# A change to a kernel

A Trainium2 kernel in raw Bass. Each change is traced through the code before it is run; then its result is given, and at the end why.

## The inputs

The reference program's inputs, by name, type and shape:

~~~text
x: float32 [12500, 32]
src: int32 [200000]
dst: int32 [200000]
edge_attr_16: float32 [200000, 16]
edge_attr_32: float32 [200000, 32]
L0_gnn_w: float32 [4, 32, 32]
L0_gnn_fc_w: float32 [1, 64]
L0_gnn_fc_b: float32 [1]
L0_gnn_bias: float32 [32]
L1_gnn_W1: float32 [32, 16]
L1_gnn_b1: float32 [16]
L1_gnn_W2: float32 [16, 32]
L1_gnn_b2: float32 [32]
L1_gnn_W3: float32 [32, 16]
L1_gnn_b3: float32 [16]
L1_gnn_W4: float32 [16, 32]
L1_gnn_b4: float32 [32]
L2_gnn_W1: float32 [80, 56]
L2_gnn_b1: float32 [56]
L2_gnn_W2: float32 [56, 32]
L2_gnn_b2: float32 [32]
L3_gnn_g: float32 [1, 32]
~~~

## The kernel

This version passes the check below. Parts that the changes do not touch are left out, as marked.

~~~python
import concourse.bass as bass
from concourse import mybir
from contextlib import ExitStack
f32 = mybir.dt.float32
bf16 = mybir.dt.bfloat16
i32 = mybir.dt.int32
ALU = mybir.AluOpType
ACT = mybir.ActivationFunctionType
AX = mybir.AxisListType
P = 128
N, E, F, HEADS, HID = 12500, 200000, 32, 4, 16
ATTR, MID = 16, 56
NJ = 100
NP_REAL = N // NJ
T = 1600
EP_REAL = E // T
# ... lines 17 to 22 stand in the diff
MAGIC = 12582912.0
W_DS = 2 + ATTR + F
# ... lines 25 to 34 stand in the diff
    def sb(self, ctx, name, shape, dt=f32):
        self.n += 1
        return ctx.enter_context(self.nc.sbuf_tensor(f"{name}_{self.n}", shape, dt))
    def ps(self, ctx, name, shape, dt=f32):
        self.n += 1
        return ctx.enter_context(self.nc.psum_tensor(f"{name}_{self.n}", shape, dt))
    def sem(self, ctx, name):
# ... lines 42 to 48 left out
    def release(self, key):
        self.nc.clear_and_free_semaphores(self.owned.pop(key))
        self.nc.all_engine_barrier()
    def dram(self, name, shape, dt=f32):
        return self.nc.dram_tensor(name, shape, dt, kind="Internal").ap()
    def setup(self, ctx):
        nc, a = self.nc, self.a
        sb = lambda name, shape, dt=f32: self.sb(ctx, name, shape, dt)
        self.irow = sb("irow", [P, P])
        self.ipart = sb("ipart", [P, 1])
        self.inode = sb("inode", [P, NJ])
        self.irow_b = sb("irow_b", [P, P], bf16)
# ... lines 61 to 66 left out
        self.zero = sb("zero", [P, T // 2])
        self.edge = sb("edge", [P, T + 2 * CH, 2])
        self.z_x = self.dram("z_x", (E_PAD + N_PAD, W_XA))
        self.z_e = self.dram("z_e", (E_PAD + N_PAD, 2 * HEADS))
        self.z_2 = self.dram("z_2", (E_PAD + N_PAD, F))
        self.s_v = self.dram("s_v", (E_PAD + 1, W_V))
        self.s_m = self.dram("s_m", (E_PAD + 1, HEADS))
        self.s_1 = self.dram("s_1", (E_PAD + 1, HID))
# ... lines 75 to 81 stand in the diff
            @block.gpsimd
            def _(pool):
                nc.gpsimd.iota(self.irow[:], [[1, P]], base=0, channel_multiplier=0,
# ... lines 85 to 91 left out
            def _(v):
# ... lines 93 to 99 left out
                nc.vector.tensor_scalar(self.ident[:], self.irow[:], self.ipart[:, 0:1], None, ALU.is_equal)
                nc.vector.tensor_scalar(self.tri[:], self.irow[:], self.ipart[:, 0:1], None, ALU.is_gt)
                nc.vector.tensor_scalar(self.ident_b[:], self.irow[:], self.ipart[:, 0:1], None, ALU.is_equal)
# ... lines 103 to 128 stand in the diff
        with ExitStack() as c:
            H = self.sb(c, "H", [P, CH, NJ])
# ... lines 131 to 142 stand in the diff
            @block.vector
            def _(v):
                key = self.edge[:, :, which]
# ... lines 146 to 149 left out
                nc.vector.tensor_scalar(kp[:], kp[:], MAGIC, MAGIC, ALU.add, ALU.subtract)
                v.drain().then_inc(s_dig, 1)
                nc.vector.scalar_tensor_tensor(kj[:], kp[:], -float(NJ), key, ALU.mult, ALU.add)
# ... lines 153 to 164 stand in the diff
                            v.drain().then_inc(s_add, 1)
                    v.drain()
                v.wait_ge(s_mm, NIT * NS + 2)
                nc.vector.tensor_tensor(H[:], H[:], Hp[:, 1, :, 0:NJ], ALU.add)
# ... lines 169 to 175 left out
                v.drain().then_inc(s_rs, 1)
                v.wait_ge(s_pre, 1)
# ... lines 178 to 197 left out
            def _(pool):
                pool.wait_ge(s_dig, 1)
                with pool.Fori(0, NIT) as i:
                    hold(pool, s_mm, i * NS + 2, tick)
                    nc.gpsimd.tensor_copy(kbp[:], kp[:, bass.ds(i * 2 * TB, 2 * TB)]).then_inc(s_kp, 1)
# ... lines 203 to 211 stand in the diff
                pe.sem_inc(s_mm, 1)
                pe.sem_inc(s_add, 1)
                with pe.Fori(0, NIT) as i:
# ... lines 215 to 220 stand in the diff
                            mm = nc.tensor.matmul(Hp[:, s // GS, k, 0:NJ], ohp[:, s % 2, k, :], ohj[:, s % 2, k, 0:NJ],
                                                  start=(s % GS == 0 and k % 4 == 0), stop=(s % GS == GS - 1),
                                                  skip_group_check=True)
# ... lines 224 to 230 stand in the diff
            pay = self.sb(c, "pay", [P, 2, TB, W])
            pos = self.sb(c, "pos", [P, 2, TB], i32)
            kb = self.sb(c, "kb", [P, 2, 2 * TB + 2 * CH])
            ohp = self.sb(c, "ohp", [P, 4, CH, P], bf16)
            ohj = self.sb(c, "ohj", [P, 4, CH, P], bf16)
# ... lines 236 to 242 stand in the diff
            pD = self.ps(c, "pD", [P, CH, P])
            pG = self.ps(c, "pG", [P, CH, P])
            names = ("s_oh", "s_T", "s_cp", "s_S", "s_L", "s_G", "s_C", "s_D", "s_pos", "tick", "s_pre")
            s_oh, s_T, s_cp, s_S, s_L, s_G, s_C, s_D, s_pos, tick, s_prep = (self.sem(c, n) for n in names)
            s_ld = [self.sem(c, "s_ld") for _ in range(2)]
# ... lines 248 to 255 stand in the diff
            @block.vector
            def _(v):
                def onehots(s, buf):
                    for k in range(CH):
                        t = s * CH + k
# ... lines 261 to 266 stand in the diff
                v.drain().then_inc(s_prep, 1)
# ... lines 268 to 296 stand in the diff
                    nc.scalar.copy(ohTb[:, buf], pT[:])
                    nc.scalar.copy(ohT[:, buf], pT[:]).then_inc(s_cp, 1)
                for n in range(2):
                    act.wait_ge(s_T, n + 1)
# ... lines 301 to 306 stand in the diff
            def _(pe):
                def turn(buf):
# ... lines 309 to 340 left out
            def _(pool):
                with pool.Fori(0, NIT) as i:
                    for s in range(NS):
# ... lines 344 to 347 left out
                        for k in range(CH):
                            t = (s % STEPS) * CH + k
                            nc.gpsimd.indirect_dma_start(target[:, :], bass.IndirectOffsetOnAxis(pos[:, h, t:t + 1], 0),
                                                         pay[:, h, t, :], None).then_inc(s_sc[h], 16)
                for h in range(2):
                    pool.wait_ge(s_sc[h], NIT * TB * 16)
            @block.sync
# ... lines 355 to 365 stand in the diff
        a16 = a["edge_attr_16"].rearrange("(p t) f -> p t f", t=T)
        a32 = a["edge_attr_32"].rearrange("(p t) f -> p t f", t=T)
        dsv = self.ds.rearrange("(p t) w -> p t w", t=T)
        with ExitStack() as c:
            digits = [self.sb(c, n, [P, T + 2 * CH]) for n in ("kp", "kj")]
            C = self.sb(c, "C", [P, CH, NJ])
# ... lines 372 to 378 stand in the diff
                    for lo, hi in SPLITS:
# ... lines 380 to 391 stand in the diff
        with ExitStack() as c:
            prev, last, n = (self.sb(c, k, [P, 1]) for k in ("prev", "lastk", "n"))
            lt = self.sb(c, "lt", [P, T])
            pn = self.ps(c, "pn", [P, 1])
            s_a, s_b, s_n, s_m = (self.sem(c, k) for k in ("s_a", "s_b", "s_n", "s_m"))
            block = c.enter_context(nc.Block())
            @block.vector
            def _(v):
                key = self.edge[:, 0:T, 0]
# ... lines 401 to 404 left out
                v.wait_ge(s_b, 16)
# ... lines 406 to 409 left out
                v.wait_ge(s_m, 1)
                nc.vector.tensor_copy(falls[:], pn[:])
            @block.tensor
            def _(pe):
                pe.wait_ge(s_n, 1)
                nc.tensor.matmul(pn[:], self.ones[:], n[:], start=True, stop=True).then_inc(s_m, 1)
            @block.sync
            def _(sp):
# ... lines 418 to 425 stand in the diff
                    act.dma_start(pads[:, k * piece:(k + 1) * piece], self.zero[:, 0:piece]).then_inc(self.s_lay, 16)
                act.wait_ge(self.s_lay, 48)
                with nc.allow_non_contiguous_dma(reason="key columns"):
                    act.dma_start(dsv[:, :, 0:2], self.edge[:, 0:T, :]).then_inc(self.s_lay, 16)
                for lo, hi in SPLITS:
                    act.dma_start(dsv[lo:hi, :, 2:2 + ATTR], a16[lo:hi]).then_inc(self.s_lay, 16)
                    act.dma_start(dsv[lo:hi, :, 2 + ATTR:W_DS], a32[lo:hi]).then_inc(self.s_lay, 16)
# ... lines 433 to 436 left out
            def _(sp):
                sp.wait_ge(self.s_lay, 16 * 8)
    def order_tiles(self, ctx):
        return {
            "cont": self.sb(ctx, "cont", [P, T]),
# ... lines 442 to 446 left out
    def order(self, ctx, key, o=None):
        nc = self.nc
        o = o or self.order_tiles(ctx)
        with ExitStack() as c:
# ... lines 451 to 456 left out
            s_a, s_b, s_w, s_m = (self.sem(c, n_) for n_ in ("s_a", "s_b", "s_w", "s_m"))
            block = c.enter_context(nc.Block())
            @block.sync
            def _(sp):
                sp.wait_ge(s_a, 1)
                sp.dma_start(prev[1:P, :], last[0:P - 1, :]).then_inc(s_b, 16)
                sp.wait_ge(s_b, 16)
            @block.tensor
            def _(pe):
                pe.wait_ge(s_w, 1)
                nc.tensor.matmul(pw[:], wb[:], self.ident[:], start=True, stop=True).then_inc(s_m, 1)
# ... lines 468 to 474 left out
                nc.vector.tensor_tensor(o["cont"][:, 1:T], eq[:, 1:T], eq[:, 0:T - 1], ALU.is_equal)
                v.wait_ge(s_b, 16)
                nc.vector.tensor_tensor(o["cont"][:, 0:1], eq[:, 0:1], prev[:], ALU.is_equal)
# ... lines 478 to 490 left out
                nc.vector.tensor_tensor(whole[:], whole[:], o["cont"][:, 0:1], ALU.mult)
# ... lines 492 to 509 left out
            carry = self.sb(c, "carry", [P, W])
            row = self.sb(c, "row", [P, W])
# ... lines 512 to 516 left out
            def _(pe):
                for k, (lo, hi) in enumerate(groups):
                    if k:
                        pe.wait_ge(s_d, k)
                    nc.tensor.transpose(pt[0:hi - lo, :], tail[:, lo:hi], self.ident[:]).then_inc(s_t, 1)
                    pe.wait_ge(s_s, k + 1)
                    nc.tensor.transpose(pb[:, 0:hi - lo], sT[0:hi - lo, 0:P], self.ident[0:hi - lo, 0:hi - lo]).then_inc(s_b, 1)
# ... lines 524 to 541 left out
            def _(pool):
                nc.gpsimd.indirect_dma_start(row[:], None, s[:, :], bass.IndirectOffsetOnAxis(o["fix"][:, 0:1], 0)).then_inc(s_g, 16)
                pool.wait_ge(s_r, 1)
                nc.gpsimd.indirect_dma_start(s[:, :], bass.IndirectOffsetOnAxis(o["fix"][:, 0:1], 0), row[:], None).then_inc(s_o, 16)
                pool.wait_ge(s_o, 16)
# ... lines 547 to 552 left out
            def _(pool):
                for j in range(NJ):
                    nc.gpsimd.indirect_dma_start(out[:, j, :], None, s[:, :], bass.IndirectOffsetOnAxis(idx[:, j:j + 1], 0)).then_inc(s_g, 16)
                pool.wait_ge(s_g, 16 * NJ)
    def spread(self, z, idx, rows, table=None):
# ... lines 558 to 570 left out
            def _(sp):
                if table is not None:
                    sp.dma_start(table.rearrange("(p j) f -> p j f", j=NJ), rows[:]).then_inc(s_t, 16)
                    sp.wait_ge(s_t, 16)
# ... lines 575 to 580 left out
            def _(pool):
                nc.gpsimd.indirect_dma_start(out[:], None, table[:, :], bass.IndirectOffsetOnAxis(idx, 0)).then_inc(s_g, 16)
                pool.wait_ge(s_g, 16)
# ... lines 584 to 606 left out
            def _(act):
                for g in range(G):
                    act.wait_ge(s_t, g + 1)
                    if g >= 2:
                        act.wait_ge(s_m, g - 1)
                    nc.scalar.copy(xT[0:J * K, g % 2, :], pt[g % 2][0:J * K, :]).then_inc(s_c, 1)
            @block.vector
            def _(v):
                for g in range(G):
                    v.wait_ge(s_m, g + 1)
                    post(v, g, po[g % 2])
                    v.drain().then_inc(s_p, 1)
# ... lines 619 to 622 left out
            s_z, s_l = self.sem(c, "s_z"), self.sem(c, "s_l")
            block = c.enter_context(nc.Block())
            @block.vector
            def _(v):
                nc.vector.memset(wd[:], 0.0)
                v.drain().then_inc(s_z, 1)
            @block.sync
            def _(sp):
                sp.wait_ge(s_z, 1)
                for j in range(J):
                    sp.dma_start(wd[j * K:(j + 1) * K, j * M:(j + 1) * M], w).then_inc(s_l, 16)
                sp.wait_ge(s_l, 16 * J)
        return wd[0:J * K, :]
    def row_of(self, ctx, b, n, J=1):
        nc = self.nc
        t = self.sb(ctx, "bias", [P, J, n])
        with ExitStack() as c:
            s_l = self.sem(c, "s_l")
            block = c.enter_context(nc.Block())
            @block.sync
            def _(sp):
                for j in range(J):
                    sp.dma_start(t[:, j, :], b.rearrange("(o n) -> o n", o=1).to_broadcast([P, n])).then_inc(s_l, 16)
                sp.wait_ge(s_l, 16 * J)
        return t
    def norm(self, y):
        nc = self.nc
        with ExitStack() as c:
            m, q = self.sb(c, "m", [P, NJ]), self.sb(c, "q", [P, NJ])
            sq = self.sb(c, "sq", [P, NJ, F])
            s_v, s_q = self.sem(c, "s_v"), self.sem(c, "s_q")
# ... lines 654 to 656 left out
            def _(v):
# ... lines 658 to 668 left out
                v.drain().then_inc(s_v, 1)
# ... lines 670 to 674 left out
            def _(act):
                act.wait_ge(s_v, 1)
                nc.scalar.activation(q[:], q[:], ACT.Sqrt).then_inc(s_q, 1)
    def dst_order(self, ctx):
# ... lines 679 to 695 stand in the diff
    def attention(self, d, first_d):
        nc, a = self.nc, self.a
        with ExitStack() as top:
# ... lines 699 to 701 left out
            digits = [self.sb(sorting, n, [P, T + 2 * CH]) for n in ("kp", "kj")]
            C = self.sb(sorting, "C", [P, CH, NJ])
            self.csr(sorting, digits, 1, C, first_s, last_s)
            self.ss = self.dram("ss", (E_PAD, W_SS))
            xa_d = self.dram("xa_d", (N_PAD, W_XA))
            with ExitStack() as c:
# ... lines 708 to 714 left out
                with ExitStack() as cc:
                    s_l, s_u, s_d = (self.sem(cc, n) for n in ("s_l", "s_u", "s_d"))
                    block = cc.enter_context(nc.Block())
                    @block.sync
                    def _(sp):
                        sp.dma_start(w_s[:], a["L0_gnn_w"].rearrange("h f o -> f h o")).then_inc(s_l, 16)
                        sp.dma_start(fc[:], a["L0_gnn_fc_w"].to_broadcast([F, 2 * F])).then_inc(s_l, 16)
                        sp.dma_start(fcb[:], a["L0_gnn_fc_b"].rearrange("(o n) -> o n", o=1).to_broadcast([P, 1])).then_inc(s_l, 16)
                        sp.wait_ge(s_u, 1)
                        for j in range(4):
                            sp.dma_start(ud[j * F:(j + 1) * F, j * 8:(j + 1) * 8], u[:]).then_inc(s_d, 16)
                        sp.wait_ge(s_d, 64)
                    @block.vector
                    def _(v):
                        nc.vector.memset(ud[:], 0.0)
                        v.wait_ge(s_l, 48)
# ... lines 731 to 736 left out
                def post(v, g, po):
                    o = po[:].rearrange("p (j m) -> p j m", j=4)
                    nc.vector.tensor_scalar(ab[:, 4 * g:4 * g + 4, 0:HEADS], o[:, :, 0:HEADS], fcb[:, 0:1], None, ALU.add)
                    nc.vector.tensor_copy(xa[:, 4 * g:4 * g + 4, 0:HEADS], o[:, :, HEADS:2 * HEADS])
                self.dense(self.x, 4, F, 2 * HEADS, ud[:], post)
# ... lines 742 to 771 stand in the diff
            key0 = self.sb(o_ctx, "key0", [P, 1], i32)
            s = self.order_tiles(o_ctx)
            with ExitStack() as c:
                ka = self.sb(c, "ka", [P, T, 1 + HEADS])
                s_l = self.sem(c, "s_l")
                with ExitStack() as cc:
                    block = cc.enter_context(nc.Block())
                    @block.sync
                    def _(sp):
                        sp.dma_start(ka[:], ssv[:, :, 0:1 + HEADS]).then_inc(s_l, 16)
                        sp.wait_ge(s_l, 16)
                    @block.vector
                    def _(v):
                        v.wait_ge(s_l, 16)
                        nc.vector.tensor_copy(key0[:], ka[:, 0:1, 0])
                self.order(None, ka[:, :, 0], s)
                with ExitStack() as cc:
                    s_v, s_o = self.sem(cc, "s_v"), self.sem(cc, "s_o")
                    block = cc.enter_context(nc.Block())
                    @block.vector
                    def _(v):
                        for k in range(HEADS):
                            nc.vector.tensor_tensor_scan(ka[:, :, 1 + k], s["contm"][:], ka[:, :, 1 + k], -BIG, ALU.min, ALU.max)
                        v.drain().then_inc(s_v, 1)
                    @block.sync
                    def _(sp):
                        sp.wait_ge(s_v, 1)
                        sp.dma_start(self.s_m[0:E_PAD].rearrange("(p t) w -> p t w", t=T), ka[:, :, 1:1 + HEADS]).then_inc(s_o, 16)
                        sp.wait_ge(s_o, 16)
# ... lines 801 to 808 left out
                    def _(v):
                        nc.vector.tensor_tensor(mx[:], mx[:], ab[:, :, 0:HEADS], ALU.add)
                        v.drain()
                        nc.vector.scalar_tensor_tensor(ab[:, :, HEADS:], mx[:], 0.2, mx[:], ALU.mult, ALU.max)
                self.spread(self.z_e, first_s, ab, e_d)
            tail = self.sb(o_ctx, "tail", [P, W_V])
            self.attention_edges(s, tail, key0, e_d, ssv)
            self.join(s, tail, W_V, self.s_v, False)
            with ExitStack() as c:
                r = self.sb(c, "r", [P, NJ, W_V])
                self.fetch(self.s_v, last_s, r)
                self.attention_nodes(r)
    def attention_edges(self, s, tail, key0, e_d, ssv):
# ... lines 822 to 896 stand in the diff
        with ExitStack() as c:
            w = self.sb(c, "w0", [HF, F])
            y = self.sb(c, "y", [P, NJ, F])
            bias = self.row_of(c, a["L0_gnn_bias"], F)
            d0 = self.sb(c, "d0", [P, NJ, HEADS])
            with ExitStack() as cc:
                s_l = self.sem(cc, "s_l")
                block = cc.enter_context(nc.Block())
                @block.sync
                def _(sp):
                    sp.dma_start(w[:], a["L0_gnn_w"].rearrange("h f o -> (h f) o")).then_inc(s_l, 16)
                @block.vector
                def _(v):
# ... lines 910 to 919 left out
                    for k in range(HEADS):
                        at = r[:, :, k * F:(k + 1) * F]
# ... lines 922 to 929 left out
    def gather_sum(self, d, y_d, s_dram, tail):
        nc = self.nc
        sv = s_dram[0:E_PAD].rearrange("(p t) w -> p t w", t=T)
        with ExitStack() as c:
            buf = self.sb(c, "buf", [P, 2, TB, HID])
            idx = self.sb(c, "idx", [P, 2, TB], i32)
            cb = self.sb(c, "cb", [P, 2, TB])
            s_g = [self.sem(c, "s_g") for _ in range(2)]
            s_st = [self.sem(c, "s_st") for _ in range(2)]
# ... lines 939 to 942 left out
            def _(act):
                with act.Fori(0, NIT) as i:
                    for h in range(2):
                        hold(act, s_free[h], i + 1, tick)
                        nc.scalar.copy(idx[:, h, :], self.src_i[:, bass.ds((i * 2 + h) * TB, TB)]).then_inc(s_i, 1)
# ... lines 948 to 960 left out
                        nc.vector.tensor_copy(cb[:, h, :], d["cont"][:, bass.ds((i * 2 + h) * TB, TB)])
# ... lines 962 to 983 left out
            tail = self.sb(c, "tail", [P, HID])
# ... lines 985 to 1003 left out
                    def _(v):
                        nc.vector.tensor_tensor(h[:], h[:], y[:], ALU.add)
                        v.drain()
                        nc.vector.tensor_tensor(h[:], h[:], b_in[:].to_broadcast([P, NJ, HID]), ALU.add)
                        v.drain()
                        nc.vector.tensor_scalar(h[:], h[:], 0.0, None, ALU.max)
# ... lines 1010 to 1029 left out
            tail = self.sb(top, "tail", [P, F])
# ... lines 1031 to 1039 left out
                V = self.sb(c, "V", [P, 2, TB, F])
                idx = self.sb(c, "idx", [P, 2, TB], i32)
                cb = self.sb(c, "cb", [P, 2, 2, TB])
# ... lines 1043 to 1050 left out
                    s_m, s_l = self.sem(cc, "s_m"), self.sem(cc, "s_l")
                    block = cc.enter_context(nc.Block())
                    @block.vector
                    def _(v):
                        nc.vector.memset(w1[:], 0.0)
                        nc.vector.memset(b1[:], 1.0)
                        nc.vector.memset(tail[:], -BIG)
                        v.drain().then_inc(s_m, 1)
# ... lines 1059 to 1068 left out
                s_ld = [self.sem(c, "s_ld") for _ in range(2)]
                s_st = [self.sem(c, "s_st") for _ in range(2)]
# ... lines 1071 to 1076 left out
                    def load(i, h):
                        at = bass.ds((i * 2 + h) * TB, TB)
                        sp.dma_start(et[:, h, :, F:2 * F], z[:, at, :]).then_inc(s_ld[h], 16)
                        sp.dma_start(et[:, h, :, 2 * F:D], dsv[:, at, 2:2 + ATTR]).then_inc(s_ld[h], 16)
                    def store(i, h):
                        sp.dma_start(sv[:, bass.ds((i * 2 + h) * TB, TB), :], V[:, h]).then_inc(s_st[h], 16)
# ... lines 1083 to 1108 left out
                        nc.vector.tensor_copy(cb[:, h, 0, :], d["cont"][:, bass.ds((i * 2 + h) * TB, TB)])
# ... lines 1110 to 1186 left out
                    def _(v):
                        nc.vector.tensor_tensor(y[:], y[:], self.x[:], ALU.max)
                        v.drain()
                        nc.vector.tensor_tensor(y[:], y[:], self.x[:], ALU.add)
# ... lines 1191 to 1198 left out
                def _(v):
                    nc.vector.tensor_tensor(y[:], self.x[:], self.edge_sum[:], ALU.add)
# ... lines 1201 to 1204 left out
            def _(sp):
                for lo, hi in SPLITS:
                    sp.dma_start(self.out.rearrange("(p j) f -> p j f", j=NJ)[lo:hi], self.x[lo:hi]).then_inc(s_o, 16)
                sp.wait_ge(s_o, 32)
# ... lines 1209 to 1237 left out
~~~

## The check

Each version is built for the chip and then run in the instruction-level simulator with its race detector on. The run must end, and the outputs must be finite and agree with the reference within bounds. A version can fail by a data race, a semaphore race, a deadlock, NaN or inf, wrong values, a read of memory that it has not written, or a refusal by the build. The simulator fills memory that was never written with NaN and refuses most reads of bytes that still belong to an earlier tile.

## Change 1, to the kernel above

~~~diff
--- before.py
+++ after.py
@@ -17,6 +17,7 @@
 N_PAD, E_PAD = P * NJ, P * T
 TB = 32
 NIT = T // (2 * TB)
+LAST = NIT - 1
 CH = 8
 STEPS = TB // CH
 BIG = 3.4e38
@@ -25,10 +26,51 @@
 W_XA = HEADS + F
 W_SS = 1 + W_XA + F
 W_V = HEADS * F + HEADS + F
+BY_POOL, BY_ACT = 2, 3
+POOL_HEADS = 2
+TBA = 50
 SPLITS = ((0, 112), (112, 125))
 def hold(eng, sem, value, tick):
     eng.wait_ge(sem, value)
-    eng.sem_inc(tick, 1)
+    if not isinstance(value, int):
+        eng.sem_inc(tick, 1)
+class SpreadFill:
+    def __init__(self, b, c, d, z, table):
+        self.b, self.d, self.z = b, d, z
+        self.zt = b.sb(c, "zt", [P, 2, TB, W_XA])
+        self.carry = b.sb(c, "carry", [P, W_XA])
+        self.cb = b.sb(c, "cb", [P, TB])
+        b.first_rows(table, b.key0_i[:, 0:1], self.carry)
+        self.s_z = [b.sem(c, "s_zl") for _ in range(2)]
+        self.s_f, self.s_d, self.tick = (b.sem(c, n) for n in ("s_f", "s_d", "tick"))
+    def load(self, sp, i, h):
+        sp.dma_start(self.zt[:, h], self.z[:, bass.ds((i * 2 + h) * TB, TB), :]).then_inc(self.s_z[h], 16)
+    def free(self, sp, i, h):
+        hold(sp, self.s_d, i * 2 + h + 1, self.tick)
+    def columns(self, v, i, h, lo, hi):
+        nc = self.b.nc
+        if lo == 0:
+            hold(v, self.s_z[h], (i + 1) * 16, self.tick)
+            v.drain()
+            nc.vector.tensor_copy(self.cb[:], self.d["cont"][:, bass.ds((i * 2 + h) * TB, TB)])
+            v.drain()
+        for f in range(lo, hi):
+            nc.vector.tensor_tensor_scan(self.zt[:, h, :, f], self.cb[:], self.zt[:, h, :, f], self.carry[:, f:f + 1], ALU.mult, ALU.add)
+        if hi == W_XA:
+            v.drain()
+            nc.vector.tensor_copy(self.carry[:], self.zt[:, h, TB - 1, :]).then_inc(self.s_f, 1)
+    def first(self, v):
+        self.columns(v, 0, 0, 0, W_XA)
+    def scan(self, v, i, s):
+        n = W_XA // STEPS
+        h, k = s // STEPS, s % STEPS
+        if h == 0:
+            self.columns(v, i, 1, k * n, (k + 1) * n)
+        else:
+            self.columns(v, i + 1, 0, k * n, (k + 1) * n)
+    def deliver(self, act, i, h, pay):
+        hold(act, self.s_f, i * 2 + h + 1, self.tick)
+        self.b.nc.scalar.copy(pay[:, h, :, 1:1 + W_XA], self.zt[:, h]).then_inc(self.s_d, 1)
 class Build:
     def __init__(self, nc, a, out):
         self.nc, self.a, self.out, self.n, self.owned = nc, a, out, 0, {}
@@ -75,7 +117,7 @@
         self.s_1b = self.dram("s_1b", (E_PAD + 1, HID))
         self.s_2 = self.dram("s_2", (E_PAD + 1, F))
         with ExitStack() as c:
-            ki = self.sb(c, "ki", [P, T, 2], i32)
+            ki = self.sb(c, "ki", [P, 2, T], i32)
             s_in, s_io, s_ms = (self.sem(c, n) for n in ("s_in", "s_io", "s_ms"))
             self.s_z = self.sem(ctx, "s_z")
             block = c.enter_context(nc.Block())
@@ -103,26 +145,15 @@
                 nc.vector.tensor_scalar(self.tri_b[:], self.irow[:], self.ipart[:, 0:1], None, ALU.is_gt)
                 nc.vector.tensor_copy(self.irow_b[:], self.irow[:])
                 v.wait_ge(s_in, 16 * 6)
-                nc.vector.tensor_copy(self.edge[:, 0:T, :], ki[:])
+                nc.vector.tensor_copy(self.edge[:, 0:T, 0], ki[:, 0, :])
+                nc.vector.tensor_copy(self.edge[:, 0:T, 1], ki[:, 1, :])
             @block.sync
             def _(sp):
                 sp.wait_ge(s_ms, 1)
                 for lo, hi in SPLITS:
                     sp.dma_start(self.x[lo:hi], a["x"].rearrange("(p j) f -> p j f", j=NJ)[lo:hi]).then_inc(s_in, 16)
-                    with nc.allow_non_contiguous_dma(reason="keys interleaved"):
-                        for k, name in ((0, "dst"), (1, "src")):
-                            sp.dma_start(ki[lo:hi, :, k], a[name].rearrange("(p t) -> p t", t=T)[lo:hi]).then_inc(s_in, 16)
-                n = 0
-                for z in (self.z_x, self.z_e, self.z_2):
-                    w = z.shape[1]
-                    rows = z[0:E_PAD].rearrange("(p t) w -> p (t w)", p=P)
-                    for k in range(2 * w):
-                        sp.dma_start(rows[:, k * T // 2:(k + 1) * T // 2], self.zero[:]).then_inc(self.s_z, 16)
-                        n += 1
-                for s in (self.s_v, self.s_m, self.s_1, self.s_1b, self.s_2):
-                    sp.dma_start(s[E_PAD:E_PAD + 1, :], self.zero[0:1, 0:s.shape[1]]).then_inc(self.s_z, 16)
-                    n += 1
-                self.zeroed = 16 * n
+                    for k, name in ((0, "dst"), (1, "src")):
+                        sp.dma_start(ki[lo:hi, k, :], a[name].rearrange("(p t) -> p t", t=T)[lo:hi]).then_inc(s_in, 16)
     def csr(self, ctx, digits, which, C, first, last):
         nc = self.nc
         kp, kj = digits
@@ -131,12 +162,15 @@
             cnt, incl, start, full, t1, t2 = (self.sb(c, n, [P, NJ]) for n in ("cnt", "incl", "start", "full", "t1", "t2"))
             kbp = self.sb(c, "kbp", [P, 2 * TB])
             kbj = self.sb(c, "kbj", [P, 2 * TB])
+            kbv = self.sb(c, "kbv", [P, 2 * TB])
+            nkb = self.sb(c, "nkb", [P, 2 * TB])
+            sq = self.sb(c, "sq", [P, BY_ACT, P])
             ohp = self.sb(c, "ohp", [P, 2, CH, P], bf16)
             ohj = self.sb(c, "ohj", [P, 2, CH, P], bf16)
             Hp = self.ps(c, "Hp", [P, 2, CH, P])
             pre = self.ps(c, "pre", [P, 1])
-            names = ("s_dig", "s_kp", "s_oj", "s_op", "s_mm", "s_add", "s_rs", "s_pre", "tick")
-            s_dig, s_kp, s_oj, s_op, s_mm, s_add, s_rs, s_pre, tick = (self.sem(c, n) for n in names)
+            names = ("s_dig", "s_kp", "s_oa", "s_oj", "s_op", "s_mm", "s_add", "s_rs", "s_pre", "tick")
+            s_dig, s_kp, s_oa, s_oj, s_op, s_mm, s_add, s_rs, s_pre, tick = (self.sem(c, n) for n in names)
             block = c.enter_context(nc.Block())
             NS = 2 * STEPS
             GS = NS // 2
@@ -153,12 +187,15 @@
                 v.drain()
                 with v.Fori(0, NIT) as i:
                     nc.vector.tensor_copy(kbj[:], kj[:, bass.ds(i * 2 * TB, 2 * TB)])
+                    nc.vector.tensor_copy(kbv[:], kp[:, bass.ds(i * 2 * TB, 2 * TB)])
                     v.drain()
                     for s in range(NS):
                         hold(v, s_mm, i * NS + s + 1, tick)
                         for k in range(CH):
                             oh = nc.vector.tensor_scalar(ohj[:, s % 2, k, 0:NJ], self.irow_b[:, 0:NJ],
                                                          kbj[:, s * CH + k:s * CH + k + 1], None, ALU.is_equal)
+                        for k in range(BY_POOL + BY_ACT, CH):
+                            oh = nc.vector.tensor_scalar(ohp[:, s % 2, k, :], self.irow_b[:], kbv[:, s * CH + k:s * CH + k + 1], None, ALU.is_equal)
                         oh.then_inc(s_oj, 1)
                         if s % GS == 1:
                             nc.vector.tensor_tensor(H[:], H[:], Hp[:, (s // GS + 1) % 2, :, 0:NJ], ALU.add)
@@ -203,9 +240,23 @@
                     hold(pool, s_kp, i + 1, tick)
                     for s in range(NS):
                         hold(pool, s_mm, i * NS + s + 1, tick)
-                        for k in range(CH):
+                        for k in range(BY_POOL):
                             oh = nc.gpsimd.tensor_scalar(ohp[:, s % 2, k, :], self.irow_b[:], kbp[:, s * CH + k:s * CH + k + 1], None, ALU.is_equal)
                         oh.then_inc(s_op, 1)
+            @block.scalar
+            def _(act):
+                act.wait_ge(s_dig, 1)
+                with act.Fori(0, NIT) as i:
+                    nc.scalar.activation(nkb[:], kp[:, bass.ds(i * 2 * TB, 2 * TB)], ACT.Copy, scale=-1.0)
+                    for s in range(NS):
+                        act.drain()
+                        for k in range(BY_ACT):
+                            t = s * CH + BY_POOL + k
+                            nc.scalar.activation(sq[:, k, :], self.irow[:], ACT.Square, bias=nkb[:, t:t + 1])
+                        act.drain()
+                        hold(act, s_mm, i * NS + s + 1, tick)
+                        nc.scalar.activation(ohp[:, s % 2, BY_POOL:BY_POOL + BY_ACT, :], sq[:], ACT.Relu, bias=1.0, scale=-1.0).then_inc(s_oa, 1)
+                    act.drain()
             @block.tensor
             def _(pe):
                 pe.sem_inc(s_mm, 1)
@@ -215,6 +266,7 @@
                     for s in range(NS):
                         hold(pe, s_oj, i * NS + s + 1, tick)
                         hold(pe, s_op, i * NS + s + 1, tick)
+                        hold(pe, s_oa, i * NS + s + 1, tick)
                         if s % GS == 0:
                             hold(pe, s_add, i * 2 + s // GS + 1, tick)
                         for k in range(CH):
@@ -224,7 +276,7 @@
                         mm.then_inc(s_mm, 1)
                 pe.wait_ge(s_rs, 1)
                 nc.tensor.matmul(pre[:], self.tri[:], incl[:, NJ - 1:NJ], start=True, stop=True).then_inc(s_pre, 1)
-    def sort(self, digits, C, W, rows, prepare, loads, fill):
+    def sort(self, digits, C, W, rows, prepare, loads):
         nc = self.nc
         kp, kj = digits
         with ExitStack() as c:
@@ -236,7 +288,7 @@
             ohT = self.sb(c, "ohT", [P, 2, CH, P])
             ohTb = self.sb(c, "ohTb", [P, 2, CH, P], bf16)
             Lm = self.sb(c, "Lm", [P, CH, P], bf16)
-            g = self.sb(c, "g", [P, CH, NJ])
+            g = self.sb(c, "g", [P, 2, CH, NJ])
             posf = self.sb(c, "posf", [P, CH])
             pT = self.ps(c, "pT", [P, CH, P], bf16)
             pS = self.ps(c, "pS", [P, CH, P])
@@ -248,8 +300,9 @@
             s_sc = [self.sem(c, "s_sc") for _ in range(2)]
             s_free = [self.sem(c, "s_free") for _ in range(2)]
             s_pay = self.sem(c, "s_pay")
-            extra = prepare(c)
-            nload = loads(None, None, None, None, extra)
+            fill = prepare(c)
+            nload = loads(None, None, None, None)
+            nkey = 1 if fill else 2
             block = c.enter_context(nc.Block())
             NS = 2 * STEPS
             target = rows
@@ -261,6 +314,14 @@
                         nc.vector.tensor_scalar(ohp[:, buf, k, :], self.irow_b[:], kb[:, 0, t:t + 1], None, ALU.is_equal)
                         nc.vector.tensor_scalar(ohj[:, buf, k, 0:NJ], self.irow_b[:, 0:NJ], kb[:, 1, t:t + 1], None, ALU.is_equal)
                     v.drain().then_inc(s_oh, 1)
+                def place(i, s):
+                    h, o = s // STEPS, (s % STEPS) * CH
+                    if s % STEPS == 0:
+                        hold(v, s_ld[h], (i + 1) * (16 * nload), tick)
+                    v.drain()
+                    nc.vector.tensor_reduce(posf[:], g[:, s % 2], AX.X, ALU.add)
+                    v.drain()
+                    nc.vector.tensor_copy(pos[:, h, o:o + CH], posf[:]).then_inc(s_pos, 1)
                 nc.vector.memset(pay[:], 0.0)
                 nc.vector.tensor_copy(kb[:, 0, 0:2 * CH], kp[:, 0:2 * CH])
                 nc.vector.tensor_copy(kb[:, 1, 0:2 * CH], kj[:, 0:2 * CH])
@@ -268,29 +329,32 @@
                 onehots(0, 0)
                 onehots(1, 1)
                 v.drain()
-                with v.Fori(0, NIT) as i:
+                if fill:
+                    fill.first(v)
+                def round_(i):
                     nc.vector.tensor_copy(kb[:, 0, :], kp[:, bass.ds(i * 2 * TB, 2 * TB + 2 * CH)])
                     nc.vector.tensor_copy(kb[:, 1, :], kj[:, bass.ds(i * 2 * TB, 2 * TB + 2 * CH)])
                     for s in range(NS):
                         h = s // STEPS
-                        if s % STEPS == 0:
-                            hold(v, s_ld[h], (i + 1) * (16 * nload), tick)
-                            v.drain()
-                            fill(v, i, h, pay, extra)
-                            v.drain().then_inc(s_pay, 1)
                         hold(v, s_S, i * NS + s + 1, tick)
                         nc.vector.tensor_tensor(Lm[:], pS[:], self.tri_b[:].unsqueeze(1).to_broadcast([P, CH, P]), ALU.mult).then_inc(s_L, 1)
+                        if s > 0:
+                            place(i, s - 1)
+                        else:
+                            v.drain()
                         onehots(s + 2, (s + 2) % 4)
+                        if fill and not (isinstance(i, int) and s >= STEPS):
+                            fill.scan(v, i, s)
                         hold(v, s_G, i * NS + s + 1, tick)
                         hold(v, s_D, i * NS + s + 1, tick)
                         nc.vector.tensor_tensor(C[:], C[:], pD[:, :, 0:NJ], ALU.add).then_inc(s_C, 1)
-                        nc.vector.tensor_tensor(g[:], pG[:, :, 0:NJ], ohj[:, s % 4, :, 0:NJ], ALU.mult)
-                        v.drain()
-                        nc.vector.tensor_reduce(posf[:], g[:], AX.X, ALU.add)
-                        v.drain()
-                        o = (s % STEPS) * CH
-                        nc.vector.tensor_copy(pos[:, h, o:o + CH], posf[:]).then_inc(s_pos, 1)
-                    v.drain()
+                        nc.vector.tensor_tensor(g[:, s % 2], pG[:, :, 0:NJ], ohj[:, s % 4, :, 0:NJ], ALU.mult)
+                    v.drain()
+                    place(i, NS - 1)
+                    v.drain()
+                with v.Fori(0, LAST) as i:
+                    round_(i)
+                round_(LAST)
             @block.scalar
             def _(act):
                 def copies(buf):
@@ -301,6 +365,13 @@
                     copies(n)
                 with act.Fori(0, NIT) as i:
                     for s in range(NS):
+                        h = s // STEPS
+                        if s % STEPS == 0:
+                            hold(act, s_ld[h], (i + 1) * (16 * nload), tick)
+                            at = bass.ds((i * 2 + h) * TB, TB)
+                            if fill:
+                                fill.deliver(act, i, h, pay)
+                            nc.scalar.copy(pay[:, h, :, 0:nkey], self.edge[:, at, 2 - nkey:2]).then_inc(s_pay, 1)
                         hold(act, s_T, i * NS + s + 3, tick)
                         copies(s % 2)
             @block.tensor
@@ -355,11 +426,16 @@
             def _(sp):
                 sp.wait_ge(s_prep, 1)
                 for h in range(2):
-                    loads(sp, 0, h, (pay, s_ld[h]), extra)
+                    loads(sp, 0, h, (pay, s_ld[h]))
+                    if fill:
+                        fill.load(sp, 0, h)
                 with sp.Fori(0, NIT - 1) as i:
                     for h in range(2):
+                        if fill:
+                            fill.free(sp, i, h)
+                            fill.load(sp, i + 1, h)
                         hold(sp, s_sc[h], (i + 1) * (TB * 16), tick)
-                        loads(sp, i + 1, h, (pay, s_ld[h]), extra)
+                        loads(sp, i + 1, h, (pay, s_ld[h]))
     def sort_by_dst(self, first_d, last_d):
         nc, a = self.nc, self.a
         self.ds = self.dram("ds", (E_PAD, W_DS))
@@ -372,7 +448,7 @@
             falls = self.sb(c, "falls", [P, 1], i32)
             self.lay_down(falls, dsv, a16, a32)
             self.csr(c, digits, 0, C, first_d, last_d)
-            def loads(sp, i, h, to, extra):
+            def loads(sp, i, h, to):
                 if sp is not None:
                     pay, done = to
                     at = bass.ds((i * 2 + h) * TB, TB)
@@ -380,12 +456,21 @@
                         sp.dma_start(pay[lo:hi, h, :, 2:2 + ATTR], a16[lo:hi, at, :]).then_inc(done, 16)
                         sp.dma_start(pay[lo:hi, h, :, 2 + ATTR:W_DS], a32[lo:hi, at, :]).then_inc(done, 16)
                 return 4
-            def fill(v, i, h, pay, extra):
-                nc.vector.tensor_copy(pay[:, h, :, 0:2], self.edge[:, bass.ds((i * 2 + h) * TB, TB), :])
             self.laid_down()
             unsorted = nc.values_load(falls[0:1, 0:1], min_val=0, max_val=E_PAD)
             with nc.If(unsorted > 0):
-                self.sort(digits, C, W_DS, self.ds, lambda c: None, loads, fill)
+                self.sort(digits, C, W_DS, self.ds, lambda c: None, loads)
+                self.reload_keys()
+    def reload_keys(self):
+        nc = self.nc
+        with ExitStack() as c:
+            s_l = self.sem(c, "s_l")
+            block = c.enter_context(nc.Block())
+            @block.sync
+            def _(sp):
+                with nc.allow_non_contiguous_dma(reason="key columns of the sorted rows"):
+                    sp.dma_start(self.edge[:, 0:T, :], self.ds.rearrange("(p t) w -> p t w", t=T)[:, :, 0:2]).then_inc(s_l, 16)
+                sp.wait_ge(s_l, 16)
     def lay_down(self, falls, dsv, a16, a32):
         nc = self.nc
         self.s_lay = self.sem(self.top, "s_lay")
@@ -418,8 +503,20 @@
                 sp.wait_ge(s_a, 1)
                 sp.dma_start(prev[1:P, :], last[0:P - 1, :]).then_inc(s_b, 16)
                 sp.wait_ge(s_b, 16)
+                n = 0
+                for z in (self.z_x, self.z_e, self.z_2):
+                    w = z.shape[1]
+                    rows = z[0:E_PAD].rearrange("(p t) w -> p (t w)", p=P)
+                    for k in range(2 * w):
+                        sp.dma_start(rows[:, k * T // 2:(k + 1) * T // 2], self.zero[:]).then_inc(self.s_z, 16)
+                        n += 1
+                for s in (self.s_v, self.s_m, self.s_1, self.s_1b, self.s_2):
+                    sp.dma_start(s[E_PAD:E_PAD + 1, :], self.zero[0:1, 0:s.shape[1]]).then_inc(self.s_z, 16)
+                    n += 1
+                self.zeroed = 16 * n
             @block.scalar
             def _(act):
+                act.wait_ge(s_b, 16)
                 pads = self.ds[E:E_PAD].rearrange("a w -> (a w)").rearrange("(p c) -> p c", p=P)
                 piece = pads.shape[1] // 3
                 for k in range(3):
@@ -679,17 +776,9 @@
         nc = self.nc
         self.src_i = self.sb(ctx, "src_i", [P, T], i32)
         self.key0_i = self.sb(ctx, "key0_i", [P, 1], i32)
-        with ExitStack() as c:
-            s_l = self.sem(c, "s_l")
-            block = c.enter_context(nc.Block())
-            @block.sync
-            def _(sp):
-                with nc.allow_non_contiguous_dma(reason="key columns of the sorted rows"):
-                    sp.dma_start(self.edge[:, 0:T, :], self.ds.rearrange("(p t) w -> p t w", t=T)[:, :, 0:2]).then_inc(s_l, 16)
-                sp.wait_ge(s_l, 16)
+        with nc.Block() as block:
             @block.vector
             def _(v):
-                v.wait_ge(s_l, 16)
                 nc.vector.tensor_copy(self.src_i[:], self.edge[:, 0:T, 1])
                 nc.vector.tensor_copy(self.key0_i[:], self.edge[:, 0:1, 0])
         return self.order(ctx, self.edge[:, 0:T, 0])
@@ -742,30 +831,13 @@
                 self.spread(self.z_x, first_d, xa, xa_d)
             z = self.z_x[0:E_PAD].rearrange("(p t) w -> p t w", t=T)
             dsv = self.ds.rearrange("(p t) w -> p t w", t=T)
-            def prepare(c):
-                zt = self.sb(c, "zt", [P, 2, TB, W_XA])
-                carry = self.sb(c, "carry", [P, W_XA])
-                cb = self.sb(c, "cb", [P, TB])
-                self.first_rows(xa_d, self.key0_i[:, 0:1], carry)
-                return zt, carry, cb
-            def loads(sp, i, h, to, extra):
+            def loads(sp, i, h, to):
                 if sp is not None:
                     pay, done = to
                     at = bass.ds((i * 2 + h) * TB, TB)
-                    sp.dma_start(extra[0][:, h], z[:, at, :]).then_inc(done, 16)
                     sp.dma_start(pay[:, h, :, 1 + W_XA:W_SS], dsv[:, at, 2 + ATTR:W_DS]).then_inc(done, 16)
-                return 2
-            def fill(v, i, h, pay, extra):
-                zt, carry, cb = extra
-                at = bass.ds((i * 2 + h) * TB, TB)
-                nc.vector.tensor_copy(cb[:], d["cont"][:, at])
-                nc.vector.tensor_copy(pay[:, h, :, 0], self.edge[:, at, 1])
-                v.drain()
-                for f in range(W_XA):
-                    nc.vector.tensor_tensor_scan(pay[:, h, :, 1 + f], cb[:], zt[:, h, :, f], carry[:, f:f + 1], ALU.mult, ALU.add)
-                v.drain()
-                nc.vector.tensor_copy(carry[:], pay[:, h, TB - 1, 1:1 + W_XA])
-            self.sort(digits, C, W_SS, self.ss, prepare, loads, fill)
+                return 1
+            self.sort(digits, C, W_SS, self.ss, lambda c: SpreadFill(self, c, d, z, xa_d), loads)
             sorting.close()
             o_ctx = top.enter_context(ExitStack())
             ssv = self.ss.rearrange("(p t) w -> p t w", t=T)
@@ -822,75 +894,111 @@
         nc = self.nc
         ze = self.z_e[0:E_PAD].rearrange("(p t) w -> p t w", t=T)
         sv = self.s_v[0:E_PAD].rearrange("(p t) w -> p t w", t=T)
-        with ExitStack() as c:
-            row = self.sb(c, "row", [P, 2, TB, W_SS])
-            ex = self.sb(c, "ex", [P, 2, TB, 2 * HEADS])
+        ROUNDS = T // (2 * TBA)
+        HF = HEADS * F
+        with ExitStack() as c:
+            row = self.sb(c, "row", [P, 2, TBA, W_SS])
+            ex = self.sb(c, "ex", [P, 2, TBA, 2 * HEADS])
             ecar = self.sb(c, "ecar", [P, 2 * HEADS])
-            V = self.sb(c, "V", [P, 2, TB, W_V])
-            e = self.sb(c, "e", [P, 2, TB, HEADS])
-            p = self.sb(c, "p", [P, 2, TB, HEADS])
-            cb = self.sb(c, "cb", [P, 2, TB])
+            V = self.sb(c, "V", [P, 2, TBA, W_V])
+            e = self.sb(c, "e", [P, 2, TBA, HEADS])
+            p = self.sb(c, "p", [P, 2, TBA, HEADS])
+            cb = self.sb(c, "cb", [P, 2, TBA])
             self.first_rows(e_d, key0[:, 0:1], ecar)
             s_ld = [self.sem(c, "s_ld") for _ in range(2)]
             s_st = [self.sem(c, "s_st") for _ in range(2)]
-            s_e, s_p, s_r, s_v, tick = (self.sem(c, n) for n in ("s_e", "s_p", "s_r", "s_v", "tick"))
-            block = c.enter_context(nc.Block())
+            s_vf = [self.sem(c, "s_vf") for _ in range(2)]
+            names = ("s_e", "s_p", "s_x", "s_y", "s_m", "s_v", "tick")
+            s_e, s_p, s_x, s_y, s_m, s_v, tick = (self.sem(c, n) for n in names)
+            block = c.enter_context(nc.Block())
+            def spot(i, h):
+                return bass.ds((i * 2 + h) * TBA, TBA)
             @block.vector
             def _(v):
+                def scores(i, h):
+                    nc.vector.tensor_copy(cb[:, h, :], s["cont"][:, spot(i, h)])
+                    hold(v, s_ld[h], (i + 1) * 32, tick)
+                    v.drain()
+                    for k in range(2 * HEADS):
+                        nc.vector.tensor_tensor_scan(ex[:, h, :, k], cb[:, h, :], ex[:, h, :, k], ecar[:, k:k + 1], ALU.mult, ALU.add)
+                    v.drain()
+                    nc.vector.tensor_copy(ecar[:], ex[:, h, TBA - 1, :])
+                    nc.vector.tensor_tensor(e[:, h], ex[:, h, :, 0:HEADS], row[:, h, :, 1:1 + HEADS], ALU.add)
+                    v.drain()
+                    nc.vector.scalar_tensor_tensor(e[:, h], e[:, h], 0.2, e[:, h], ALU.mult, ALU.max)
+                    v.drain()
+                    nc.vector.tensor_tensor(e[:, h], e[:, h], ex[:, h, :, HEADS:], ALU.subtract).then_inc(s_e, 1)
+                def sums(i, h):
+                    b = i * 2 + h
+                    for k in range(POOL_HEADS, HEADS):
+                        if k == POOL_HEADS:
+                            hold(v, s_p, b + 1, tick)
+                            hold(v, s_vf[h], i + 1, tick)
+                        nc.vector.tensor_tensor(V[:, h, :, k * F:(k + 1) * F], row[:, h, :, 1 + HEADS:1 + W_XA],
+                                                p[:, h, :, k:k + 1].to_broadcast([P, TBA, F]), ALU.mult)
+                    v.drain().then_inc(s_y, 1)
+                    hold(v, s_x, b + 1, tick)
+                    hold(v, s_m, b + 1, tick)
+                    for k in range(W_V):
+                        nc.vector.tensor_tensor_scan(V[:, h, :, k], cb[:, h, :], V[:, h, :, k], tail[:, k:k + 1], ALU.mult, ALU.add)
+                    v.drain()
+                    nc.vector.tensor_copy(tail[:], V[:, h, TBA - 1, :]).then_inc(s_v, 1)
                 nc.vector.memset(tail[:], 0.0)
-                with v.Fori(0, NIT) as i:
-                    for h in range(2):
-                        nc.vector.tensor_copy(cb[:, h, :], s["cont"][:, bass.ds((i * 2 + h) * TB, TB)])
-                        hold(v, s_ld[h], (i + 1) * 32, tick)
-                        v.drain()
-                        for k in range(2 * HEADS):
-                            nc.vector.tensor_tensor_scan(ex[:, h, :, k], cb[:, h, :], ex[:, h, :, k], ecar[:, k:k + 1], ALU.mult, ALU.add)
-                        v.drain()
-                        nc.vector.tensor_copy(ecar[:], ex[:, h, TB - 1, :])
-                        nc.vector.tensor_tensor(e[:, h], ex[:, h, :, 0:HEADS], row[:, h, :, 1:1 + HEADS], ALU.add)
-                        v.drain()
-                        nc.vector.scalar_tensor_tensor(p[:, h], e[:, h], 0.2, e[:, h], ALU.mult, ALU.max)
-                        v.drain()
-                        nc.vector.tensor_tensor(e[:, h], p[:, h], ex[:, h, :, HEADS:], ALU.subtract)
-                        v.drain().then_inc(s_e, 1)
-                        hold(v, s_p, i * 2 + h + 1, tick)
-                        for k in range(HEADS):
-                            nc.vector.tensor_tensor(V[:, h, :, k * F:(k + 1) * F], row[:, h, :, 1 + HEADS:1 + W_XA],
-                                                    p[:, h, :, k:k + 1].to_broadcast([P, TB, F]), ALU.mult)
-                        nc.vector.tensor_copy(V[:, h, :, HEADS * F:HEADS * F + HEADS], p[:, h])
-                        nc.vector.tensor_copy(V[:, h, :, HEADS * F + HEADS:], row[:, h, :, 1 + W_XA:])
-                        v.drain().then_inc(s_r, 1)
-                        for k in range(W_V):
-                            nc.vector.tensor_tensor_scan(V[:, h, :, k], cb[:, h, :], V[:, h, :, k], tail[:, k:k + 1], ALU.mult, ALU.add)
-                        v.drain().then_inc(s_v, 1)
-                        nc.vector.tensor_copy(tail[:], V[:, h, TB - 1, :])
+                scores(0, 0)
+                with v.Fori(0, ROUNDS - 1) as i:
+                    scores(i, 1)
+                    sums(i, 0)
+                    scores(i + 1, 0)
+                    sums(i, 1)
+                    v.drain()
+                scores(ROUNDS - 1, 1)
+                sums(ROUNDS - 1, 0)
+                sums(ROUNDS - 1, 1)
             @block.scalar
             def _(act):
-                with act.Fori(0, NIT) as i:
+                with act.Fori(0, ROUNDS) as i:
                     for h in range(2):
                         hold(act, s_e, i * 2 + h + 1, tick)
                         nc.scalar.activation(p[:, h], e[:, h], ACT.Exp).then_inc(s_p, 1)
+                        hold(act, s_vf[h], i + 1, tick)
+                        nc.scalar.copy(V[:, h, :, HF + HEADS:], row[:, h, :, 1 + W_XA:])
+                        hold(act, s_p, i * 2 + h + 1, tick)
+                        nc.scalar.copy(V[:, h, :, HF:HF + HEADS], p[:, h]).then_inc(s_x, 1)
+            @block.gpsimd
+            def _(pool):
+                with pool.Fori(0, ROUNDS) as i:
+                    for h in range(2):
+                        hold(pool, s_p, i * 2 + h + 1, tick)
+                        hold(pool, s_vf[h], i + 1, tick)
+                        for k in range(POOL_HEADS):
+                            m = nc.gpsimd.tensor_tensor(V[:, h, :, k * F:(k + 1) * F], row[:, h, :, 1 + HEADS:1 + W_XA],
+                                                        p[:, h, :, k:k + 1].to_broadcast([P, TBA, F]), ALU.mult)
+                        m.then_inc(s_m, 1)
             @block.sync
             def _(sp):
                 def load(i, h):
-                    at = bass.ds((i * 2 + h) * TB, TB)
-                    sp.dma_start(row[:, h], ssv[:, at, :]).then_inc(s_ld[h], 16)
-                    sp.dma_start(ex[:, h], ze[:, at, :]).then_inc(s_ld[h], 16)
+                    sp.dma_start(row[:, h], ssv[:, spot(i, h), :]).then_inc(s_ld[h], 16)
+                    sp.dma_start(ex[:, h], ze[:, spot(i, h), :]).then_inc(s_ld[h], 16)
+                def taken(i, h):
+                    hold(sp, s_x, i * 2 + h + 1, tick)
+                    hold(sp, s_y, i * 2 + h + 1, tick)
+                    hold(sp, s_m, i * 2 + h + 1, tick)
                 def store(i, h):
-                    sp.dma_start(sv[:, bass.ds((i * 2 + h) * TB, TB), :], V[:, h]).then_inc(s_st[h], 16)
+                    hold(sp, s_v, i * 2 + h + 1, tick)
+                    sp.dma_start(sv[:, spot(i, h), :], V[:, h]).then_inc(s_st[h], 16)
                 for h in range(2):
+                    sp.sem_inc(s_vf[h], 1)
                     load(0, h)
-                with sp.Fori(0, NIT - 1) as i:
+                with sp.Fori(0, ROUNDS - 1) as i:
                     for h in range(2):
-                        hold(sp, s_v, i * 2 + h + 1, tick)
+                        taken(i, h)
+                        load(i + 1, h)
                         store(i, h)
-                        hold(sp, s_st[h], i * 16 + 16, tick)
-                        load(i + 1, h)
+                        hold(sp, s_st[h], i * 16 + 16, s_vf[h])
                 for h in range(2):
-                    sp.wait_ge(s_v, 2 * (NIT - 1) + h + 1)
-                    store(NIT - 1, h)
+                    store(ROUNDS - 1, h)
                 for h in range(2):
-                    sp.wait_ge(s_st[h], 16 * NIT)
+                    sp.wait_ge(s_st[h], 16 * ROUNDS)
     def attention_nodes(self, r):
         nc, a = self.nc, self.a
         HF = HEADS * F
~~~

### Trace

1. The diff, hunk by hunk.
- Constants: `LAST`=24, `BY_POOL, BY_ACT = 2, 3`, `POOL_HEADS = 2`, `TBA = 50`. `hold` raises `tick` only for a non-int value. New class `SpreadFill` (zt, carry, cb, s_z, s_f, s_d).
- setup: `ki` becomes [P, 2, T]; zeroing DMAs leave.
- csr: `kbv`, `nkb`, `sq`, `s_oa`; one-hots are split over Pool, Scalar and Vector.
- sort: `g` doubled, `place` delayed a step, `round_(LAST)` peeled, `pay` keys and fill copied by Scalar, sync loads zt.
- sort_by_dst: `reload_keys` inside the If. lay_down: zeroing DMAs arrive, Scalar waits `s_b`.
- dst_order: key load removed. attention: new fill. attention_edges: rewritten with `TBA` and `s_vf`, `s_x`, `s_y`, `s_m`.

2. csr coverage. Pool writes k=0,1 of `ohp`; Scalar writes `BY_POOL:BY_POOL + BY_ACT` = 2..4; Vector writes `range(5, 8)`. All 8 are written. Each engine holds `s_mm >= i*8+s+1`. PE starts it at 2 (two `pe.sem_inc(s_mm, 1)`), so s=2 needs 3, meaning matmul group 0 is finished with buffer 0. PE waits `s_oj`, `s_op`, `s_oa` at i*8+s+1, with 200 increments each over the run. Complete.

3. Scalar's values in csr. Square(irow − kp) is 0 on a match and at least 1 elsewhere; Relu(1 − sq) gives 1 or 0. Is `sq` or `nkb` read too early or overwritten under a reader? `act.drain()` stands before the Squares, again before Relu, and at round end before `nkb` is rewritten. `kp` is ready through `act.wait_ge(s_dig, 1)`. `kbv` is drained after its copy, and `v.drain()` ends the round. The ScalarE page gives scale and bias as immediates or [128,1] pointers, so both forms are legal. This holds.

4. setup and lay_down. `s_in` still gets 2×3 = 6 DMAs, matching `16 * 6`. The pad-row fill of `ki` is in left-out lines. Is anything zeroed too late? The zero DMAs (152+5 = 157, on `self.s_z`) run from lay_down; `self.zeroed` is assigned there while lay_down is built, before attention. No printed consumer comes between. The source `self.zero` is unchanged. `s_lay` gets 3+1+4 = 8 DMAs, matching `16 * 8`. `s_b` is one increment of 16 with several waiters at 16, which is unambiguous.

5. Edge keys. If the input is sorted, the If is skipped and `edge` already holds the order; otherwise `reload_keys` reads `ds` after Pool's `pool.wait_ge(s_sc[h], NIT * TB * 16)` and waits 16 itself. dst_order's removed `s_l` wait is therefore replaced. `nkey` = 2 copies columns 0:2 for dst; `nkey` = 1 copies `edge[:, at, 1:2]`, the source key, as the old fill did.

6. sort, the zt chain. W_XA=36, n=9. `first` covers (0,0): `s_z[0]` ≥ 16, `s_f`=1. Round i: s=0..3 finish (i,1), `s_f`=2i+2; s=4..7 finish (i+1,0), `s_f`=2i+3. `deliver` wants 2i+h+1, which matches. Middle i=12: deliver wants 25 and 26. Last: loop i=23 scans (24,0) on `s_z[0]` ≥ 400, with 1+24 = 25 loads; the peeled round scans (24,1), also 400, giving `s_f`=50, what deliver(24,1) wants. zt is reloaded only after `s_d` ≥ 2i+h+1, posted by the Scalar copy that read it; that copy followed `s_f`, so Vector's scans are over.

7. Carry and cb hazards. `columns` drains before writing `cb`, after it, and before the carry copy; the next scan that reads the new carry begins a block with lo == 0 and its drains. Closed.

8. Does the zt chain deadlock? At s=4 of round i Vector wants zt(i+1,0). Sync issues it after `s_sc[1]` of round i-1, whose positions were all posted by `place(i, NS - 1)` before round i, and after deliver(i,0), which needs `s_f`=2i+1 from round i-1. Scalar at s=4 stops for `s_f`=2i+2, which Vector posts at s=3. Vector needs step 3's pS for that, and Scalar copied that step's transposes at its s=1. No cycle shows.

9. `pay` and `pos` reuse. Scalar writes `pay` columns after `s_ld[h]`, which sync filled only after `s_sc[h]` of the previous round. The last copy carries `s_pay` for the deliver copy in front of it; the PSUM page calls the ScalarE queue strict FIFO and says engine-attached updates fire on completion. `place` holds the same `s_ld[h]` before the first `pos` write of a half, so old scatters have read their offsets. nload is 4 and 1, equal to the DMAs issued on `s_ld`.

10. `g` and pG. `g[:, s % 2]` is written at s and reduced at s+1 after a drain; the other half takes the next product. `s_C` rises before the product reads pG, in both versions. What PE waits for before overwriting pG stands in left-out lines. Within a round, `s_pos` for step s now comes after S(s+1) and L(s+1); a PE wait on it before G(s+1) would fit, one before S(s+1) would not. The printed lines do not decide this. At s=0, `else: v.drain()` covers `kb` before `onehots`.

11. attention_edges counts. 1600/100 = 16 rounds. `s_vf[h]` starts at 1; `hold(sp, s_st[h], i * 16 + 16, s_vf[h])` has a non-int value, so it adds one for i=0..14, reaching 16, as round 15 wants. `s_ld`: 16 loads of 32 = 512, wanted by scores(15,h). Final stores wait `s_v` 31 and 32; `s_st` ends at 256 = 16*16.

12. Its buffers. V columns: Pool 0..63, Vector 64..127, Scalar 128..131 and 132..163, all 164. Scans wait `s_x`, `s_m` and a drain. `row` and `ex` are reloaded after `s_x`, `s_y`, `s_m`, covering all readers. Could Exp of (i+1,0) overwrite p[0] while Pool reads it? It waits `s_e`, from scores(i+1,0), which follows sums(i,0), where Vector held `s_m`. Likewise `e` is rewritten only after Vector held `s_p`. `tail` is written after a drain, and the next `s_y` drain precedes its reading.

13. Progress. Sync's iteration (i,0) loads round i+1 before storing, so scores(i+1,0) has data before sums(i,1), for which sync then waits in `taken(i, 1)`. Scalar and Pool need `s_vf[h]` from the prior iteration only. No cycle. The tiles take 27600+3200+65600+3200+400, about 100,000 bytes, up about 36 KB, against roughly 208 KiB. The known residents (x, edge, src_i, zero, order tiles) look near 70 KB.

14. Weighing. No fault follows from the printed lines. The riskiest new access is Scalar's fill of `pay` from zt, closed by `hold(act, self.s_f, ...)` and `s_d`; the delayed `s_pos` against PE's unseen waits is the residual risk. The forecast is a pass.

Verdict before the run: it passes the check (chance of passing: 79 in 100).

### Result

The version passed the check.

## Why change 1 passed

A near version failed with a data race:

~~~text
RaceCondition: Single-core race (core 0)
WRITE(pos_166) without proper synchronization with prior op READ(pos_166) that updates s_sc_193 to 11792, but this WRITE only waited on s_sc_193 >= 11776.
Prior Instruction I-5254 :  PL DMACopy out=[dt.float32@ss_set:[[69, 204800], [1, 69]]] in=[dt.float32@pay_165_set+2208:[[4416, 128], [1, 69]], dt.int32@pos_166_set+32:[[64, 128], [1, 1]], R[Pool_last_index_5252]] queue=qPoolDynamic mode=Copy oob_is_err=True cce_op=AluOpType.bypass single_packet=False ant_dge_precooked=False  update:S[s_sc_193]+=16
[cut]
~~~

From that version to this one (the hunks that bear on the fault; 3 others are left out):

~~~diff
--- before.py
+++ after.py
@@ -315,6 +315,8 @@
                         nc.vector.tensor_scalar(ohj[:, buf, k, 0:NJ], self.irow_b[:, 0:NJ], kb[:, 1, t:t + 1], None, ALU.is_equal)
                     v.drain().then_inc(s_oh, 1)
-                def place(s):
+                def place(i, s):
                     h, o = s // STEPS, (s % STEPS) * CH
+                    if s % STEPS == 0:
+                        hold(v, s_ld[h], (i + 1) * (16 * nload), tick)
                     v.drain()
                     nc.vector.tensor_reduce(posf[:], g[:, s % 2], AX.X, ALU.add)
@@ -338,5 +340,5 @@
                         nc.vector.tensor_tensor(Lm[:], pS[:], self.tri_b[:].unsqueeze(1).to_broadcast([P, CH, P]), ALU.mult).then_inc(s_L, 1)
                         if s > 0:
-                            place(s - 1)
+                            place(i, s - 1)
                         else:
                             v.drain()
@@ -349,5 +351,5 @@
                         nc.vector.tensor_tensor(g[:, s % 2], pG[:, :, 0:NJ], ohj[:, s % 4, :, 0:NJ], ALU.mult)
                     v.drain()
-                    place(NS - 1)
+                    place(i, NS - 1)
                     v.drain()
                 with v.Fori(0, LAST) as i:
~~~

The riskiest place is `pos`, a two-half buffer whose offsets Pool's scatters read while Vector refills it a round later. In this version `place(i, s)` begins each half with `hold(v, s_ld[h], (i + 1) * (16 * nload), tick)`. Sync issues `loads(sp, i + 1, h, ...)` only after `hold(sp, s_sc[h], (i + 1) * (TB * 16), tick)`, so that load's completion implies that all 32 scatters of the half are done.

The near version's `place(s)` had no such wait. Its message names scatter offset 32 in `pos`, so half 1, column 0, with rows of 69 words (`W_SS`). 11776 is 23 × 512 and 11792 is one scatter more: the first of round 23. The unordered write is then likely round 24's, in `round_(LAST)`. Its knowledge of 11776 likely came through `s_z[1]`: zt(24,1) is loaded before Sync waits for 12288. With the hold, `s_ld[1]` ≥ 400 carries 12288.

The deciding rule comes from the message: another engine's write over a scatter's offsets needs a wait that covers that scatter's own completion increment. The DMA page agrees that only the full increment shows completion.

This version also keeps `s_x` and `s_y` separate. If they were one semaphore, Scalar's 2i+2 and Vector's 2i increments could meet Sync's 4i+2 early. This fault was not run.

On a chip. No chip run of this version is shown, and a pass in the simulator leaves that open.

The trace in hindsight. The forecast was right. Step 9 decided it: "`place` holds the same `s_ld[h]` before the first `pos` write of a half" is exactly the line the near version lacked. The recounts agree: 157 zero DMAs, `s_z` at 400, `s_f` at 50, `s_vf` at 16, 100,000 bytes. Step 12 used the separate `s_x` and `s_y` without testing why they must be separate. Step 10 left PE's wait on `s_pos` open because those lines are left out, and step 13's 70 KB of residents was an estimate; the pass settles both for the build and the simulator. Step 4's pad-row fill also rested on left-out lines.

To carry over. When buffer-filling work moves from one engine to another, check whether the removed wait also protected a different buffer that the first engine still writes, here the scatter offsets in `pos`. Where two engines raise one semaphore, check whether one running ahead can meet the sum.
